# A change to a kernel

A Trainium2 kernel in raw Bass. Each change is traced through the code before it is run; then its result is given, and at the end why.

## The inputs

The reference program's inputs, by name, type and shape:

~~~text
L0_attn_x: float32 [2, 1024, 128]
L0_attn_Wq: float32 [128, 128]
L0_attn_bq: float32 [128]
L0_attn_Wk: float32 [128, 128]
L0_attn_bk: float32 [128]
L0_attn_Wv: float32 [128, 128]
L0_attn_bv: float32 [128]
L0_attn_Wo: float32 [128, 128]
L0_attn_bo: float32 [128]
L0_attn_attn_scale: float32 [1]
L0_ffn_gate_weight: float32 [32, 128]
L0_ffn_e_score_correction_bias: float32 [32]
L0_ffn_experts_gate_up: float32 [32, 128, 128]
L0_ffn_experts_down: float32 [32, 128, 64]
L0_ffn_shared_gate_w: float32 [128, 128]
L0_ffn_shared_up_w: float32 [128, 128]
L0_ffn_shared_down_w: float32 [128, 128]
~~~

## The kernel

This version passes the check below. Parts that the changes do not touch are left out, as marked.

~~~python
import concourse.bass as bass
from concourse import mybir
from concourse.alu_op_type import AluOpType as ALU
from contextlib import ExitStack
P = 128
B, T, C = 2, 1024, 128
HEADS, D = 16, 8
CHUNK = 64
E, I, TOP_K = 32, 64, 6
N_GROUP, TOPK_GROUP = 8, 4
ROUTE_SCALE = 2.5
EPS = 1e-5
BANK = 512
NTOK = B * T
NT = NTOK // P
NC = NTOK // BANK
KT = T // P
HG = 4
GPB = HEADS // HG
NG = B * GPB
STRIP = P // HG
NS = 3
NPAIR = E // 2
WIDE_G = N_GROUP + 8 - TOPK_GROUP
WIDE_E = E + 8 - TOP_K
NU = NPAIR + 1
ROWS_QK = 48
MROW = 96
K_MAX = 72
K_EXP = MROW + 3
ONES = float.fromhex("0x1.007f000000000p+0")
def max_units():
    units = []
    for qt in range(KT - 1, -1, -1):
        n = T - P * qt
        for part, (k0, m) in enumerate([(P * qt, min(n, BANK)), (P * qt + BANK, n - BANK)]):
            if m <= 0:
                continue
            per = BANK // m if BANK % m == 0 else 1
            for j in range(0, HG, per):
                units.append(([(j + a, qt, k0, m, a * m) for a in range(per)], m, part))
    return units
def exp_units():
    units = []
    for kt in range(KT - 1, -1, -1):
        n = P * (kt + 1)
        if n > BANK:
            per, stride = 1, 2 * BANK
        elif 2 * n > BANK:
            per, stride = 2, BANK
        else:
            per, stride = 4, n
        units += [(kt, j, per, stride) for j in range(0, HG, per)]
    return units
MAXU, EXPU = max_units(), exp_units()
NM = len(MAXU) + 1
NE = len(EXPU)
EXPS_UP_TO = {kt: sum(u[0] >= kt for u in EXPU) for kt in range(KT)}
PIECE = 256
PIECES = [(kt, c0) for kt in range(KT - 1, -1, -1) for c0 in range(0, P * (kt + 1), PIECE)]
NV = len(PIECES)
PIECES_UP_TO = {kt: sum(p[0] >= kt for p in PIECES) for kt in range(KT)}
UPPER_DONE = PIECES_UP_TO[KT // 2]
HALF = KT // 2
PLACE = {kt: ((KT - 1 - kt) % 2, 0) if kt >= HALF else ((HALF - 1 - kt) // 2, (HALF - 1 - kt) % 2 * BANK)
         for kt in range(KT)}
PLACE_FROM = {kt: (0, kt + 2) if kt >= HALF else (0, HALF + 1 - PLACE[kt][0]) for kt in range(KT - 2)}
PLACE_FROM.update({KT - 1: (-1, HALF - 2), KT - 2: (-1, 0)})
QUAD = 4
TAIL = ([("out", 0, t) for t in range(QUAD)] + [("turn", 0, 0), ("proj", 0, 0)]
        + [("out", 1, t) for t in range(QUAD)] + [("turn", 1, 0), ("x1T", 0, 0), ("proj", 1, 0), ("logit", 0, 0),
                                                  ("x1T", 1, 0), ("logit", 1, 0), ("comb", 0, 0), ("comb", 1, 0)])
COMB = TAIL.index(("comb", 0, 0))
TAIL_AT = dict(zip([*range(1, 15), 19, 21, 31, 32], range(len(TAIL))))
NORM_AT = (8, 15)
ROUTER_AT, ROUTER_SLICES = 22, 8
LAST = -3e38
def attention_order():
    ev, mm, vv = ([(g, n) for g in range(NG) for n in range(k)] for k in (NE, NM, NV))
    hop, rows_latency, load = 240, 5500, 6000
    LEAD = 1.5
# ... lines 82 to 89 left out
    def run_act(until):
        nonlocal act
        while act_todo:
            what, g, n, ready, cost = min(act_todo, key=lambda a: max(a[3], act))
            start = max(ready, act)
            if start > until:
                return
            act_todo.remove((what, g, n, ready, cost))
            act = start + cost
            act_order.append((what, g, n))
            {"x": x_done, "c": copied, "t": {}}[what][g, n] = act + hop
    def ready_e():
        k = i["e"]
        g, n = ev[k]
        kt = EXPU[n][0]
        out = max(m_done.get((g, NM - 1), 1e18) + rows_latency, x_done.get(ev[k - 2], 1e18) if k >= 2 else 0)
        pg, pk = PLACE_FROM[kt]
        if g + pg >= 0:
            pg += g
            out = max(out, v_done.get((pg, PIECES_UP_TO[pk] - 1), 1e18) - 300)
        return out
    def ready_m():
        k = i["m"]
        g, n = mm[k]
        if k / NM - i["e"] / NE > LEAD and i["e"] < len(ev):
            return 1e18
        out = m_done.get(mm[k - 2], 1e18) if k >= 2 else 0
        if n == NM - 1:
            out = max(out, m_done[g, n - 1] + 2 * hop)
        if g >= NS:
            out = max(out, e_done.get((g - NS, NE - 1), 1e18) + load)
        return out
    def ready_v():
        g, n = vv[i["v"]]
        kt, c0 = PIECES[n]
        out = x_done.get((g, EXPS_UP_TO[kt] - 1), 1e18) + (1200 if n + 1 == PIECES_UP_TO[kt] else 0)
        if kt == KT - 1:
            out = max(out, copied.get((g - 1, c0 // BANK), 1e18))
        return out
    def ready_t():
        return tail_ready if i["m"] == len(mm) else 1e18
    while any(i[k] < len(s) for k, s in streams.items()):
        run_act(t)
        ready = [(f(), rank, k) for rank, (k, f, s) in enumerate(
            (("t", ready_t, tt), ("m", ready_m, mm), ("e", ready_e, ev), ("v", ready_v, vv))) if i[k] < len(s)]
# ... lines 135 to 183 left out
def build(nc, a, out):
    f32, bf16, f32r = mybir.dt.float32, mybir.dt.bfloat16, mybir.dt.float32r
    ACT, AX = mybir.ActivationFunctionType, mybir.AxisListType
    ctx = ExitStack()
    with ctx:
        def sb(name, shape, dt):
            return ctx.enter_context(nc.sbuf_tensor(name, shape, dt))
        def sem(name):
            return ctx.enter_context(nc.semaphore(name))
# ... lines 193 to 202 left out
        w_raw = sb("w_raw", [P, 2, 3 * P], f32)
        w_hi, w_lo = (sb(n, [P, NU, 3 * P], f32r) for n in ("w_hi", "w_lo"))
        x = sb("x", [P, NT, C], f32)
        Vg = sb("Vg", [P, 2, KT, HG, STRIP], f32)
        rows_q = sb("rows_q", [P, NS, HG * T], bf16)
        rows_k = sb("rows_k", [P, NS, HG * T], bf16)
        mx = sb("mx", [P, 2, HG, KT], f32)
        mh = sb("mh", [HG * KT, 3, P], bf16)
        mr = sb("mr", [HG * KT, P], f32)
        oT = sb("oT", [P, NG, T], f32)
        rec = sb("rec", [P, 2, HEADS], f32)
        stats = sb("stats", [P, NT, 6], f32)
        mv = sb("mv", [P, NT, 2], f32)
        ve, half, rstd = (sb(n, [P, NT], f32) for n in ("ve", "half", "rstd"))
        csum, cs2 = sb("csum", [P, KT], f32), sb("cs2", [P, KT], f32)
        with ExitStack() as early:
            def first(name, shape, dt):
                return early.enter_context(nc.sbuf_tensor(name, shape, dt))
            xT, V = first("xT", [P, NTOK], f32), first("V", [P, NT, C], f32)
            wq, wk, wv, bvr = (first(n, [P, C], f32) for n in ("wq", "wk", "wv", "bvr"))
            first("filler", [P, 4 * C], f32)
            probs = first("probs", [P, 2, HG * T], f32)
        x1hi, x1lo = (sb(n, [P, NTOK], f32r) for n in ("x1hi", "x1lo"))
        att, attT = (sb(n, [P, QUAD * C], f32) for n in ("att", "attT"))
        sg, au, hh, moT = (sb(n, [P, 2, BANK], f32) for n in ("sg", "au", "hh", "moT"))
        hhi, hlo = (sb(n, [P, 2, BANK], f32r) for n in ("hhi", "hlo"))
        yy = sb("yy", [P, 2, QUAD, C], f32)
        q32 = oT[:, 0, :].rearrange("p (s n) -> p s n", s=2)
        r32 = oT[:, 1, :].rearrange("p (s n) -> p s n", s=2)
        parts = oT[:, 2:8, :].rearrange("p a b -> p (a b)").bitcast(bf16).rearrange("p (s h n) -> p s h n", h=3,
                                                                                    n=BANK)
        work = oT[:, 0:GPB, :].rearrange("p a b -> p (a b)")
        at = [0]
        def piece_of(n):
            at[0] += n
            return work[:, at[0] - n:at[0]]
        sc, sfc, comb, ex = (piece_of(KT * E) for _ in range(4))
        comb3 = comb.rearrange("p (t e) -> p t e", e=E)
        gs, g_rest = (piece_of(KT * WIDE_G).rearrange("p (t g) -> p t g", g=WIDE_G) for _ in range(2))
        msk, rest = (piece_of(KT * WIDE_E).rearrange("p (t e) -> p t e", e=WIDE_E) for _ in range(2))
        keep = piece_of(KT * N_GROUP).rearrange("p (t g) -> p t g", g=N_GROUP)
        g8, m8 = (piece_of(KT * 8).rearrange("p (t k) -> p t k", k=8) for _ in range(2))
        combT = rows_q[0:E, NS - 1, :].bitcast(f32)
        comb_rows = rows_k[:, NS - 1, :].bitcast(f32).rearrange("p (s t) -> p s t", t=BANK)
        CB = HG * T // 2 // BANK
        ps = ctx.enter_context(nc.psum_tensor("ps", [P, 8 * BANK], f32))
        def bank(n, cols=BANK, at=0):
            return ps[:, n * BANK + at:n * BANK + at + cols]
        wq_loaded = sem("wq_loaded")
        proj_loaded = sem("proj_loaded")
        xT_loaded = [sem(f"xT_loaded_{n}") for n in range(NC)]
        ones_set = sem("ones_set")
        attn_consts_loaded = sem("attn_consts_loaded")
        tail_consts_loaded = sem("tail_consts_loaded")
        comb_stored = [sem(f"comb_stored_{n}") for n in range(NC)]
        comb_rows_loaded = [sem(f"comb_rows_loaded_{n}") for n in range(CB)]
        unit_loaded = [sem("unit_loaded_0"), sem("unit_loaded_1")]
        bq_scaled = sem("bq_scaled")
        proj_done = sem("proj_done")
        proj_copied = sem("proj_copied")
        split_steps = sem("split_steps")
        parts_ready = sem("parts_ready")
        parts_stored = [sem("parts_stored_0"), sem("parts_stored_1")]
        v_projected = sem("v_projected")
# ... lines 267 to 300 left out
        comb_by_expert = sem("comb_by_expert")
        gates_ready, ups_ready = sem("gates_ready"), sem("ups_ready")
        silu_ready = sem("silu_ready")
        gated_ready = sem("gated_ready")
        hidden_ready = sem("hidden_ready")
        hidden_high = sem("hidden_high")
        hidden_low = sem("hidden_low")
        down_done = sem("down_done")
        sum_copied = sem("sum_copied")
        sum_by_token = sem("sum_by_token")
        y_summed = sem("y_summed")
        y_ready = sem("y_ready")
        squares_masked = sem("squares_masked")
        out_stored = [sem("out_stored_0"), sem("out_stored_1")]
        tail_read = [sem("tail_read_6"), sem("tail_read_7")]
        scr = a["scratch"]
        def pairs(i):
            return i - (i + NU - 1) // NU
        def wait_read(eng, i):
            if i % NU:
                eng.wait_ge(gated_ready, pairs(i + 1))
            else:
                eng.wait_ge(hidden_ready, i + 1)
        TOP = 6 + NM % 2
        FIRST_BANKS = (6, 7, 0, 1)
        def max_bank(g, n):
            return FIRST_BANKS[n % len(FIRST_BANKS)] if g == 0 else 6 + n % 2
        ACC, BACK = 6, 7
        BACK_AT = {34: 0, 39: 1, 55: 2}
        SUM_AT = {at + 2: n for at, n in BACK_AT.items()}
        STORE_AT = {at + 9: n for at, n in SUM_AT.items() if n < NC - 2}
        ROOT_AT = {NORM_AT[0] + 1: (2, 2 * QUAD), NORM_AT[1] + 1: (3, 3 * QUAD),
                   **{at + 2: (4 + n, QUAD * n) for at, n in SUM_AT.items()}, NC * NU: (7, 3 * QUAD)}
        def tail_bank(b, k):
            which = k % 2 if b == 0 else 1
            return tail_read[which], bank(6 + which)
        def tail_count(b, k):
            return k // 2 + 1 if b == 0 else len(TAIL) // 2 + k + 1
        def wait_step(eng, b, k):
            eng.wait_ge(tail_bank(b, k)[0], tail_count(b, k))
        pe_order, act_order, masks_before, _ = attention_order()
        block = ctx.enter_context(nc.Block())
        @block.sync
        def _(sp):
            def load_chunk(n):
                sp.dma_start(xT[:, n * BANK:(n + 1) * BANK],
                             a["xT"][:, n * BANK:(n + 1) * BANK]).then_inc(xT_loaded[n], 16)
# ... lines 348 to 360 left out
            def load_rows(g):
# ... lines 362 to 364 left out
                s = g % NS
                for which, dst, reps in ((0, rows_q, None), (1, rows_k, 3)):
                    part = scr[which, b, :, r, :].rearrange("h (d j) t -> h d (j t)", d=D)
                    if reps is None:
# ... lines 369 to 372 left out
                    for at, n, src in spans:
                        sp.dma_start(dst[at:at + n, s, :], src).then_inc(rows_loaded[s], 16)
            for n in range(2 * NC):
                q_or_k, n4 = n % 2, n // 2
# ... lines 377 to 392 left out
            def load_unit(u):
                if u >= 2:
                    sp.wait_ge(unit_split_steps, 2 * (u - 1))
                sp.dma_start(w_raw[:, u % 2, :], a["unitT"][:, u, :]).then_inc(unit_loaded[u % 2], 16)
            def store_max(g):
                s = g % NS
                sp.wait_ge(max_split, g + 1)
                for h in range(3):
                    sp.dma_start(rows_q[MROW + h:MROW + h + 1, s, :], mh[:, h, :]).then_inc(max_rows_loaded[s], 16)
            def store_output(n):
                sp.wait_ge(y_ready, QUAD * (n + 1))
                sp.dma_start(out[n * BANK:(n + 1) * BANK, :].rearrange("(t p) c -> p t c", p=P),
                             yy[:, n % 2, :, :]).then_inc(out_stored[n % 2], 16)
# ... lines 406 to 416 left out
            for n in range(NC):
                sp.wait_ge(comb_stored[n], 16)
                for u in range(NPAIR):
# ... lines 420 to 425 left out
                    for e in range(2):
                        sp.dma_start(comb_rows[e * I:(e + 1) * I, p % CB, :],
                                     a["weights"][2 * u + e:2 * u + e + 1, n * BANK:(n + 1) * BANK]
                                     .to_broadcast([I, BANK])).then_inc(comb_rows_loaded[p % CB], 16)
            store_output(NC - 2)
            store_output(NC - 1)
# ... lines 432 to 434 left out
        def _(pool):
            for s in range(1, NS):
                pool.memset(rows_q[0:MROW, s, :].bitcast(f32), 0.0).then_inc(slots_cleared, 1)
                pool.memset(rows_k[0:MROW, s, :].bitcast(f32), 0.0).then_inc(slots_cleared, 1)
                pool.wait_ge(slots_cleared, 3 * s - 1)
                pool.memset(rows_k[MROW:P, s, :].bitcast(f32), ONES).then_inc(slots_cleared, 1)
                pool.wait_ge(slots_cleared, 3 * s)
            pool.memset(half[:, :], -0.5).then_inc(consts_set, 1)
# ... lines 443 to 446 left out
            def values(g):
                pool.wait_ge(v_ready, 2 * (g // GPB + 1))
                if g >= 2:
                    pool.wait_ge(values_used, NV * (g - 1))
                c0 = (g % GPB) * STRIP
                src = V[:, (g // GPB) * KT:(g // GPB + 1) * KT, c0:c0 + STRIP]
                pool.tensor_copy(Vg[:, g % 2, :, :, 0:D],
                                 src.rearrange("p k (j d) -> p k j d", d=D)).then_inc(values_ready, 1)
                pool.wait_ge(values_ready, g + 1)
            def mask(g, kt):
                pool.wait_ge(exps_ready, NE * g + EXPS_UP_TO[kt])
                slot, c = PLACE[kt]
                v = probs[:, slot, :].rearrange("p (j t) -> p j t", j=HG)
                first_chunk = v[0:CHUNK, :, c + kt * P:c + (kt + 1) * P].rearrange("p j (c t) -> p j c t", c=2)
                second_chunk = v[CHUNK:P, :, c + kt * P + CHUNK:c + (kt + 1) * P]
# ... lines 462 to 468 left out
            def split_unit(u):
                pool.wait_ge(unit_loaded[u % 2], 16 * (u // 2 + 1))
                pool.tensor_copy(w_hi[:, u, :], w_raw[:, u % 2, :]).then_inc(unit_split_steps, 1)
                pool.wait_ge(unit_split_steps, 2 * u + 1)
                pool.tensor_tensor(w_lo[:, u, :], w_raw[:, u % 2, :], w_hi[:, u, :],
                                   ALU.subtract).then_inc(unit_split_steps, 1)
                pool.wait_ge(unit_split_steps, 2 * u + 2)
            def root(n, at, k):
                pool.wait_ge(var_ready, n + 1)
                pool.tensor_tensor(rstd[:, at:at + k], ve[:, at:at + k], half[:, at:at + k],
                                   ALU.pow).then_inc(rstd_ready, 1)
                pool.wait_ge(rstd_ready, n + 1)
            values(0)
            pool.wait_ge(tail_consts_loaded, 16 * 5)
            pool.tensor_tensor(x[:, :, :], x[:, :, :], bob[:, :].unsqueeze(1).to_broadcast([P, NT, C]),
                               ALU.add).then_inc(x_biased, 1)
            pool.wait_ge(x_biased, 1)
            u = 0
            for g in range(NG):
                for kt in range(KT - 1, -1, -1):
                    mask(g, kt)
                    for q in range(2):
                        if KT * g + KT - kt == masks_before[q]:
                            root(q, q * QUAD, QUAD)
                    if kt == KT - 2 and g + 1 < NG:
                        values(g + 1)
                    if kt in (6, 5, 4) and u < NU:
                        split_unit(u)
                        u += 1
            def low_part(i):
                pool.wait_ge(hidden_high, i + 1)
                if i >= 2:
                    pool.wait_ge(down_done, i - 1)
                pool.tensor_tensor(hlo[:, i % 2, :], hh[:, i % 2, :], hhi[:, i % 2, :],
                                   ALU.subtract).then_inc(hidden_low, 1)
            for i in range(NC * NU):
                if i in ROOT_AT:
                    n, at_ = ROOT_AT[i]
                    root(n, at_, QUAD)
                low_part(i)
            root(*ROOT_AT[NC * NU], QUAD)
        @block.scalar
        def _(act):
            act.wait_ge(proj_loaded, 64)
            act.activation(bqs[:, :], bq[:, :], ACT.Copy, scale=scale[:, 0:1]).then_inc(bq_scaled, 1)
            act.wait_ge(bq_scaled, 1)
            for n in range(2 * NC):
                act.wait_ge(proj_done, n + 1)
                if n >= 2:
                    act.wait_ge(parts_ready, n - 1)
                how = dict(scale=scale[:, 0:1], bias=bqs[:, 0:1]) if n % 2 == 0 else dict(bias=bk[:, 0:1])
                act.activation(q32[:, n % 2, :], bank(n % 2), ACT.Identity, **how).then_inc(proj_copied, 1)
                act.activation(parts[:, n, 0, :], bank(n % 2), ACT.Identity, **how).then_inc(proj_copied, 1)
            for n in range(NC):
                act.wait_ge(v_projected, n + 1)
                act.copy(V[:, 4 * n:4 * n + 4, :], bank(2 + n).rearrange("p (t c) -> p t c", c=C)).then_inc(v_ready, 1)
            def exponentials(g, n):
                kt, j, per, stride = EXPU[n]
# ... lines 527 to 529 left out
                if g + pg >= 0:
                    act.wait_ge(values_used, NV * (g + pg) + PIECES_UP_TO[pk])
                slot, c = PLACE[kt]
                src = ps[:, (n % 2) * 2 * BANK:(n % 2 + 1) * 2 * BANK]
                if per > 1:
                    src = src[:, 0:per * stride].rearrange("p (j n) -> p j n", j=per)[:, :, 0:cols]
                    dst = probs[:, slot, :].rearrange("p (j n) -> p j n", j=HG)[:, j:j + per, c:c + cols]
                else:
                    src = src[:, 0:cols]
                    dst = probs[:, slot, j * T + c:j * T + c + cols]
                act.activation(dst, src, ACT.Exp).then_inc(exps_ready, 1)
            def copy_output(g, h):
                act.wait_ge(values_used, NV * g + (UPPER_DONE if h else NV))
                act.copy(oT[:, g, h * BANK:(h + 1) * BANK], bank(4 + h)).then_inc(output_copied[h], 1)
            def tail_step(b, k):
                kind, q, _ = TAIL[k]
                n, (o, src) = 2 * b + q, tail_bank(b, k)
                if kind == "turn":
                    act.wait_ge(out_by_channel, n + 1)
                    act.copy(attT[:, :], src).then_inc(o, 1)
                elif kind == "x1T":
                    act.wait_ge(x1_by_channel, n + 1)
                    if n == 0:
                        act.wait_ge(values_ready, NG)
                    act.copy(x1hi[:, n * BANK:(n + 1) * BANK], src).then_inc(x1_high, 1)
                elif kind == "logit":
                    act.wait_ge(logits_ready, n + 1)
                    if n == 2:
                        act.wait_ge(comb_ready, 1)
                    first, second = ex[:, 0:QUAD * E], ex[:, QUAD * E:]
                    if q == 0:
                        act.copy(first, src[:, 0:QUAD * E]).then_inc(o, 1)
                    else:
                        act.activation(second, src[:, 0:QUAD * E], ACT.Exp, scale=-1.0).then_inc(o, 1)
                        k0 = TAIL.index(("logit", 0, 0))
                        act.wait_ge(tail_bank(b, k0)[0], tail_count(b, k0))
                        act.activation(first, first, ACT.Exp, scale=-1.0).then_inc(first_exps, 1)
                elif kind == "comb":
                    act.wait_ge(comb_by_expert, n + 1)
                    cols = slice(n * BANK, (n + 1) * BANK)
                    act.copy(combT[:, cols], src[0:E, :]).then_inc(o, 1)
                    act.wait_ge(o, tail_count(b, k))
                    act.dma_start(a["weights"][:, cols], combT[:, cols]).then_inc(comb_stored[n], 16)
            for kind, g, n in act_order:
                if kind == "x":
                    exponentials(g, n)
                elif kind == "c":
                    copy_output(g, n)
                else:
                    tail_step(g, n)
            def expert_sum(n):
                act.wait_ge(down_done, NU * (n + 1))
                if n >= 2:
                    act.wait_ge(sum_by_token, n - 1)
                act.copy(moT[:, n % 2, :], bank(ACC)).then_inc(sum_copied, 1)
            def high_part(i):
                act.wait_ge(hidden_ready, i + 1)
                if i >= 2:
                    act.wait_ge(down_done, i - 1)
                act.copy(hhi[:, i % 2, :], hh[:, i % 2, :]).then_inc(hidden_high, 1)
            for i in range(NC * NU + 1):
                if i >= NU and i % NU == 2:
                    expert_sum(i // NU - 1)
                if i - 1 in TAIL_AT:
                    tail_step(1, TAIL_AT[i - 1])
                if i < NC * NU:
                    act.wait_ge(gates_ready, i + 1)
                    if i >= 2:
                        wait_read(act, i - 2)
                    act.activation(sg[:, i % 2, :], bank(i % 2), ACT.Silu).then_inc(silu_ready, 1)
                if COMB + i < len(TAIL):
                    tail_step(0, COMB + i)
                if i >= 1:
                    high_part(i - 1)
            expert_sum(NC - 1)
        @block.vector
        def _(dve):
            dve.memset(ones[:, :], 1.0).then_inc(ones_set, 1)
            dve.memset(rows_q[0:MROW, 0, :].bitcast(f32), 0.0).then_inc(slot0_cleared, 1)
            dve.memset(rows_k[0:MROW, 0, :].bitcast(f32), 0.0).then_inc(slot0_cleared, 1)
            dve.memset(rows_k[MROW:P, 0, :].bitcast(f32), ONES).then_inc(slot0_cleared, 1)
            for n in range(2 * NC):
                s = n % 2
                dve.wait_ge(proj_copied, 2 * n + 2)
                dve.tensor_tensor(r32[:, s, :], q32[:, s, :], parts[:, n, 0, :], ALU.subtract).then_inc(split_steps, 1)
                dve.wait_ge(split_steps, 2 * n + 1)
                dve.tensor_copy(parts[:, n, 1, :], r32[:, s, :]).then_inc(split_steps, 1)
                dve.wait_ge(split_steps, 2 * n + 2)
                dve.tensor_tensor(parts[:, n, 2, :], r32[:, s, :], parts[:, n, 1, :],
                                  ALU.subtract).then_inc(parts_ready, 1)
            def maxima(g):
                for n, (cells, m, part) in enumerate(MAXU):
                    j, qt = cells[0][:2]
                    per = len(cells)
                    dve.wait_ge(max_scores, NM * g + n + 1)
                    src = bank(max_bank(g, n), per * m).rearrange("p (j m) -> p j m", j=per)
                    dve.tensor_reduce(mx[:, part, j:j + per, qt], src, AX.X, ALU.max).then_inc(max_read, 1)
                wide = KT - BANK // P
# ... lines 628 to 630 left out
                if g >= 1:
                    dve.wait_ge(max_rows_loaded[(g - 1) % NS], 48 * ((g - 1) // NS + 1))
                top = bank(TOP, P)[0:HG * KT, :]
                dve.wait_ge(max_scores, NM * (g + 1))
                dve.tensor_scalar(mh[:, 0, :], top, -1.0, None, ALU.mult).then_inc(max_split_steps, 1)
# ... lines 636 to 650 left out
            def steps_before(n):
                steps[0] += n
                return steps[0] - n
            def output(b, k):
# ... lines 655 to 659 left out
                dve.wait_ge(sums_inverted, t + 1)
                if i == 0 and t:
                    dve.wait_ge(out_by_channel, 2 * b + q)
                if t == 0:
# ... lines 664 to 667 left out
            def residual(b, k):
                n, (done, src) = 2 * b + TAIL[k][1], tail_bank(b, k)
                dve.wait_ge(projected, n + 1)
                quad = x[:, QUAD * n:QUAD * (n + 1), :]
                dve.tensor_tensor(quad, src.rearrange("p (t c) -> p t c", c=C), quad, ALU.add).then_inc(done, 1)
            def statistics(b, k):
                n, (done, _) = 2 * b + TAIL[k][1], tail_bank(b, k)
                dve.wait_ge(done, tail_count(b, k))
                for t in range(QUAD * n, QUAD * (n + 1)):
                    dve.bn_stats(stats[:, t, :], x[:, t, :]).then_inc(stats_ready, 1)
            def aggregate(n, before):
                dve.wait_ge(stats_ready, before + QUAD)
                for t in range(QUAD * n, QUAD * (n + 1)):
                    dve.bn_aggr(mv[:, t, :], stats[:, t, :]).then_inc(moments_ready, 1)
                dve.wait_ge(moments_ready, before + QUAD)
                quad = slice(QUAD * n, QUAD * (n + 1))
                dve.tensor_scalar(ve[:, quad], mv[:, quad, 1], EPS, None, ALU.add).then_inc(var_ready, 1)
            def first_norm(n, before):
                dve.wait_ge(rstd_ready, before + 1)
                for t in range(QUAD * n, QUAD * (n + 1)):
                    dve.tensor_scalar(x[:, t, :], x[:, t, :], mv[:, t, 0:1], rstd[:, t:t + 1],
                                      ALU.subtract, ALU.mult).then_inc(x1_normed, 1)
            def x1_low(b, k):
                n, (done, src) = 2 * b + TAIL[k][1], tail_bank(b, k)
                dve.wait_ge(x1_high, n + 1)
                cols = slice(n * BANK, (n + 1) * BANK)
                dve.tensor_tensor(x1lo[:, cols], src, x1hi[:, cols], ALU.subtract).then_inc(done, 1)
# ... lines 695 to 763 left out
            def tail(b, at):
                k = TAIL_AT.get(at - 1)
                if k is not None and TAIL[k][0] == "out":
                    output(b, k)
                elif k is not None and TAIL[k][0] == "proj":
                    residual(b, k)
                elif k is not None and TAIL[k][0] == "x1T":
                    x1_low(b, k)
                for q, first_at in enumerate(NORM_AT):
# ... lines 773 to 784 left out
            def second_sum(n):
                dve.wait_ge(sum_by_token, n + 1)
                if n >= 2:
                    dve.wait_ge(out_stored[n % 2], 16 * (n // 2))
                dve.tensor_tensor(yy[:, n % 2, :, :], bank(BACK).rearrange("p (t c) -> p t c", c=C),
                                  x[:, QUAD * n:QUAD * (n + 1), :], ALU.add).then_inc(y_summed, 1)
            def second_norm(n, step):
                if step == 0:
                    second_sum(n)
                elif step == 1:
                    dve.wait_ge(y_summed, n + 1)
                    for t in range(QUAD * n, QUAD * (n + 1)):
                        dve.bn_stats(stats[:, t, :], yy[:, n % 2, t % QUAD, :]).then_inc(stats_ready, 1)
                elif step == 2:
                    aggregate(n, QUAD * (4 + n))
                else:
                    dve.wait_ge(rstd_ready, (4 + n) + 1)
                    for t in range(QUAD * n, QUAD * (n + 1)):
                        y = yy[:, n % 2, t % QUAD, :]
                        dve.tensor_scalar(y, y, mv[:, t, 0:1], rstd[:, t:t + 1], ALU.subtract,
                                          ALU.mult).then_inc(y_ready, 1)
            for i in range(NC * NU):
                n, u = i // NU, i % NU
                if i < ROUTER_AT + ROUTER_SLICES:
                    tail(1, i)
                for first_at, m in SUM_AT.items():
                    if i - first_at in (0, 1, 2, 4):
                        second_norm(m, i - first_at)
                dve.wait_ge(silu_ready, i + 1)
                dve.wait_ge(ups_ready, i + 1)
                if i >= 2:
                    dve.wait_ge(hidden_low, i - 1)
                if u:
                    dve.tensor_tensor(au[:, i % 2, :], bank(2 + i % 2), sg[:, i % 2, :],
                                      ALU.mult).then_inc(gated_ready, 1)
                    dve.wait_ge(gated_ready, pairs(i + 1))
                    p = NPAIR * n + u - 1
                    dve.wait_ge(comb_rows_loaded[p % CB], 32 * (p // CB + 1))
                    dve.tensor_tensor(hh[:, i % 2, :], comb_rows[:, p % CB, :], au[:, i % 2, :],
                                      ALU.mult).then_inc(hidden_ready, 1)
                else:
                    dve.tensor_tensor(hh[:, i % 2, :], bank(2 + i % 2), sg[:, i % 2, :],
                                      ALU.mult).then_inc(hidden_ready, 1)
            for step in (0, 1, 2, 4):
                second_norm(NC - 1, step)
        @block.tensor
        def _(pe):
            pe.wait_ge(wq_loaded, 16)
            for n in range(2 * NC):
                if n == 1:
                    pe.wait_ge(proj_loaded, 64)
                if n % 2 == 0:
                    pe.wait_ge(xT_loaded[n // 2], 16)
                if n >= 2:
                    pe.wait_ge(proj_copied, 2 * (n - 1))
                n4 = n // 2
                pe.matmul(bank(n % 2), (wq, wk)[n % 2][:, :], xT[:, n4 * BANK:(n4 + 1) * BANK],
                          start=True, stop=True).then_inc(proj_done, 1)
            pe.wait_ge(attn_consts_loaded, 16 * 5)
            pe.wait_ge(ones_set, 1)
            for n in range(NC):
                for t in range(4):
                    tt = 4 * n + t
                    pe.matmul(bank(2 + n, P, t * P), xT[:, tt * P:(tt + 1) * P], wv[:, :],
                              start=True, stop=False)
                    mm = pe.matmul(bank(2 + n, P, t * P), ones[0:1, :], bvr[0:1, :], start=False, stop=True)
                mm.then_inc(v_projected, 1)
            def max_unit(g, n):
                s = g % NS
                if n == 0:
                    pe.wait_ge(rows_loaded[s], 96 * (g // NS + 1))
                if g == 0 and n == 2:
                    pe.wait_ge(proj_copied, 4 * NC)
                turn = len(FIRST_BANKS) if g == 0 else 2
                if n >= turn and n < NM - 1:
                    pe.wait_ge(max_read, (NM - 1) * g + n + 1 - turn)
                elif g >= 1 and n == 0:
                    pe.wait_ge(max_read, (NM - 1) * g)
                elif g >= 1:
                    pe.wait_ge(max_split_steps, 3 * g - 1)
                if n == NM - 1:
                    pe.wait_ge(max_joined, g + 1)
                    pe.transpose(bank(TOP, P)[0:HG * KT, :], mx[:, 0, :, :].rearrange("p j q -> p (j q)"),
                                 ident[:, :]).then_inc(max_scores, 1)
                    return
                cells, _, part = MAXU[n]
                for j, qt, k0, m, at in cells:
                    q = rows_q[0:K_MAX, s, j * T + qt * P:j * T + (qt + 1) * P]
                    mm = pe.matmul(bank(max_bank(g, n), m, at), q, rows_k[0:K_MAX, s, j * T + k0:j * T + k0 + m],
                                   start=True, stop=part == 1)
                    if part == 0:
                        mm = pe.matmul(bank(max_bank(g, n), P, at), identb[:, :], mask_qk[:, :], start=False,
                                       stop=True)
                mm.then_inc(max_scores, 1)
            def exp_unit(g, n):
                s = g % NS
                kt, j0, per, stride = EXPU[n]
                if n == 0:
                    pe.wait_ge(rows_loaded[s], 96 * (g // NS + 1))
                    pe.wait_ge(max_rows_loaded[s], 48 * (g // NS + 1))
                if g == 0 and n == 1:
                    pe.wait_ge(v_ready, NC)
                if NE * g + n >= 2:
                    pe.wait_ge(exps_ready, NE * g + n - 1)
                cols = P * (kt + 1)
                for a_ in range(per):
                    j = j0 + a_
                    base = (n % 2) * 2 * BANK + a_ * stride
                    k = rows_k[0:K_EXP, s, j * T + kt * P:j * T + (kt + 1) * P]
                    for c0 in range(0, cols, BANK):
                        m = min(BANK, cols - c0)
# ... lines 896 to 899 left out
            def values(g, n):
# ... lines 901 to 908 left out
                m = min(PIECE, P * (kt + 1) - c0)
                slot, c = PLACE[kt]
                for j in range(HG):
                    mm = pe.matmul(ps[STRIP * j:STRIP * (j + 1), 4 * BANK + c0:4 * BANK + c0 + m],
                                   Vg[:, g % 2, kt, j, :], probs[:, slot, j * T + c + c0:j * T + c + c0 + m],
                                   start=kt == KT - 1 and c0 % BANK == 0, stop=n + 1 in (UPPER_DONE, NV),
                                   tile_position=(0, STRIP * j), skip_group_check=True)
                mm.then_inc(values_used, 1)
            def tail_step(b, k):
                kind, q, i = TAIL[k]
                n, (done, dst) = 2 * b + q, tail_bank(b, k)
                if b == 0 and k < 2:
                    pe.wait_ge(*((max_read, (NM - 1) * NG) if k == 0 else (max_split_steps, 3 * NG - 1)))
                else:
                    pe.wait_ge(done, tail_count(b, k) - 1)
                if kind == "out":
                    if q == 0 and i == 0:
                        for h in range(2):
                            pe.wait_ge(output_copied[h], GPB * (b + 1))
                    t = QUAD * q + i
                    for g in range(GPB):
                        mm = pe.transpose(dst[:, g * P:(g + 1) * P], oT[:, b * GPB + g, t * P:(t + 1) * P],
                                          ident[:, :])
                    mm.then_inc(out_by_token, 1)
                elif kind == "turn":
                    last = TAIL.index(("out", q, QUAD - 1))
                    wait_step(pe, b, last)
                    wait_step(pe, b, last - 1)
                    for t in range(QUAD):
                        mm = pe.transpose(dst[:, t * P:(t + 1) * P], att[:, t * C:(t + 1) * C], ident[:, :])
                    mm.then_inc(out_by_channel, 1)
                elif kind == "proj":
                    wait_step(pe, b, TAIL.index(("turn", q, 0)))
                    for t in range(QUAD):
                        mm = pe.matmul(dst[:, t * P:(t + 1) * P], attT[:, t * P:(t + 1) * P], wo[:, :],
                                       start=True, stop=True)
                    mm.then_inc(projected, 1)
                elif kind == "x1T":
                    pe.wait_ge(x1_normed, QUAD * (n + 1))
                    for t in range(QUAD):
                        mm = pe.transpose(dst[:, t * P:(t + 1) * P], x[:, QUAD * n + t, :], ident[:, :])
                    mm.then_inc(x1_by_channel, 1)
                elif kind == "logit":
                    wait_step(pe, b, TAIL.index(("x1T", q, 0)))
                    pe.wait_ge(gate_split, 2)
                    for t in range(QUAD):
                        cols = slice((QUAD * n + t) * P, (QUAD * n + t + 1) * P)
                        o = dst[:, t * E:(t + 1) * E]
                        pe.matmul(o, x1hi[:, cols], gate_hi[:, :], start=True, stop=False)
                        pe.matmul(o, x1hi[:, cols], gate_lo[:, :], start=False, stop=False)
                        mm = pe.matmul(o, x1lo[:, cols], gate_hi[:, :], start=False, stop=True)
                    mm.then_inc(logits_ready, 1)
                else:
                    pe.wait_ge(comb_ready, b + 1)
                    for t in range(QUAD):
                        mm = pe.transpose(dst[0:E, t * P:(t + 1) * P], comb3[:, QUAD * q + t, :], ident[:, :])
                    mm.then_inc(comb_by_expert, 1)
            def up(i):
                n, u = i // NU, i % NU
                cols = slice(n * BANK, (n + 1) * BANK)
                for half_, dst, ready in ((0, bank(i % 2), gates_ready), (1, bank(2 + i % 2), ups_ready)):
                    if i >= 2 and half_ == 0:
                        pe.wait_ge(silu_ready, i - 1)
                    if i >= 2 and half_ == 1:
                        wait_read(pe, i - 2)
                    w = slice(half_ * P, (half_ + 1) * P)
                    pe.matmul(dst, w_hi[:, u, w], x1hi[:, cols], start=True, stop=False)
                    pe.matmul(dst, w_hi[:, u, w], x1lo[:, cols], start=False, stop=False)
                    pe.matmul(dst, w_lo[:, u, w], x1hi[:, cols], start=False, stop=True).then_inc(ready, 1)
            for kind, g, n in pe_order:
                if kind == "e":
                    exp_unit(g, n)
                elif kind == "m":
                    max_unit(g, n)
                elif kind == "v":
                    i = n - (NV - 3)
                    if g == NG - 1 and i in (0, 1):
                        if i == 0:
                            pe.wait_ge(unit_split_steps, 2 * NU)
                            pe.wait_ge(exps_ready, NE * NG)
                        up(i)
                    values(g, n)
                else:
                    tail_step(g, n)
            def down(i):
                n, u = i // NU, i % NU
                pe.wait_ge(hidden_low, i + 1)
                if u == 0 and n >= 1:
                    pe.wait_ge(sum_copied, n)
                w = slice(2 * P, 3 * P)
                pe.matmul(bank(ACC), w_hi[:, u, w], hhi[:, i % 2, :], start=u == 0, stop=False)
                pe.matmul(bank(ACC), w_lo[:, u, w], hhi[:, i % 2, :], start=False, stop=False)
                pe.matmul(bank(ACC), w_hi[:, u, w], hlo[:, i % 2, :], start=False,
                          stop=u == NU - 1).then_inc(down_done, 1)
            def back(n):
                pe.wait_ge(sum_copied, n + 1)
                if n == 0:
                    wait_step(pe, 1, TAIL.index(("comb", 1, 0)))
                else:
                    pe.wait_ge(y_summed, n)
                for t in range(QUAD):
                    mm = pe.transpose(bank(BACK, P, t * P), moT[:, n % 2, t * P:(t + 1) * P], ident[:, :])
                mm.then_inc(sum_by_token, 1)
            for k in range(COMB, len(TAIL)):
                tail_step(0, k)
            for h in range(2):
                pe.wait_ge(output_copied[h], NG)
            for i in range(NC * NU + 2):
                if 2 <= i < NC * NU:
                    up(i)
                if i in BACK_AT:
                    back(BACK_AT[i])
                if i >= 2:
                    down(i - 2)
                if i in TAIL_AT:
                    tail_step(1, TAIL_AT[i])
            back(NC - 1)
def kernel(**inputs):
    import numpy as np
    import ml_dtypes
    import concourse.bacc as bacc
    from concourse import mybir as mb
    from concourse.bass_utils import run_bass_kernel_spmd as run
    v = {k: np.asarray(a) for k, a in inputs.items()}
    def by_depth(w):
        return w.reshape(GPB, HG, D, -1).transpose(0, 2, 1, 3).reshape(C, -1)
    gate_up = v["L0_ffn_experts_gate_up"].reshape(NPAIR, 2, 2, I, C).transpose(4, 0, 2, 1, 3).reshape(C, NPAIR, 2 * P)
    shared = np.concatenate([v["L0_ffn_shared_gate_w"].T, v["L0_ffn_shared_up_w"].T], 1)[:, None, :]
    down = v["L0_ffn_experts_down"].reshape(NPAIR, 2, C, I).transpose(1, 3, 0, 2).reshape(P, NPAIR, C)
    tokens = v["L0_attn_x"].reshape(NTOK, C)
    at = np.arange(P)
    qb, kb = (at // CHUNK * CHUNK)[:, None], (at // CHUNK * CHUNK)[None, :]
    masked = (qb >= kb) & (at[None, :] - at[:, None] - 2 * (kb - qb) >= 1)
    mask = np.where(masked, np.float32(-3e38), np.float32(0)).astype(ml_dtypes.bfloat16)
    arrays = {
# ... lines 1044 to 1050 left out
        "unitT": np.concatenate([np.concatenate([shared, gate_up], 1),
                                 np.concatenate([v["L0_ffn_shared_down_w"].T[:, None, :], down], 1)], 2),
        "ident": np.eye(P, dtype=np.float32), "ident_bf16": np.eye(P, dtype=ml_dtypes.bfloat16),
        "mask_qk": mask,
    }
    nc = bacc.Bacc("TRN2", target_bir_lowering=False, num_devices=1)
    feeds, a = {}, {}
    for name, array in arrays.items():
        array = np.ascontiguousarray(array)
        feeds[f"in_{name}"] = array
        a[name] = nc.dram_tensor(f"in_{name}", array.shape, mb.dt.from_np(array.dtype), kind="ExternalInput").ap()
    a["scratch"] = nc.dram_tensor("scratch", (2, B, 3, C, T), mb.dt.bfloat16).ap()
    a["weights"] = nc.dram_tensor("weights", (E, NTOK), mb.dt.float32).ap()
    out = nc.dram_tensor("out", (NTOK, C), mb.dt.float32, kind="ExternalOutput").ap()
# ... lines 1065 to 1068 left out
~~~

## The check

Each version is built for the chip and then run in the instruction-level simulator with its race detector on. The run must end, and the outputs must be finite and agree with the reference within bounds. A version can fail by a data race, a semaphore race, a deadlock, NaN or inf, wrong values, a read of memory that it has not written, or a refusal by the build. The simulator fills memory that was never written with NaN and refuses most reads of bytes that still belong to an earlier tile.

## Change 1, to the kernel above

~~~diff
--- before.py
+++ after.py
@@ -24,6 +24,7 @@
 WIDE_G = N_GROUP + 8 - TOPK_GROUP
 WIDE_E = E + 8 - TOP_K
 NU = NPAIR + 1
+AHEAD = 3
 ROWS_QK = 48
 MROW = 96
 K_MAX = 72
@@ -224,8 +225,8 @@
             probs = first("probs", [P, 2, HG * T], f32)
         x1hi, x1lo = (sb(n, [P, NTOK], f32r) for n in ("x1hi", "x1lo"))
         att, attT = (sb(n, [P, QUAD * C], f32) for n in ("att", "attT"))
-        sg, au, hh, moT = (sb(n, [P, 2, BANK], f32) for n in ("sg", "au", "hh", "moT"))
-        hhi, hlo = (sb(n, [P, 2, BANK], f32r) for n in ("hhi", "hlo"))
+        moT = sb("moT", [P, 2, BANK], f32)
+        hhi, hlo = (sb(n, [P, AHEAD, BANK], f32r) for n in ("hhi", "hlo"))
         yy = sb("yy", [P, 2, QUAD, C], f32)
         q32 = oT[:, 0, :].rearrange("p (s n) -> p s n", s=2)
         r32 = oT[:, 1, :].rearrange("p (s n) -> p s n", s=2)
@@ -245,6 +246,8 @@
         combT = rows_q[0:E, NS - 1, :].bitcast(f32)
         comb_rows = rows_k[:, NS - 1, :].bitcast(f32).rearrange("p (s t) -> p s t", t=BANK)
         CB = HG * T // 2 // BANK
+        sg, au, hh = (rows[:, slot, 0:2 * AHEAD * BANK].bitcast(f32).rearrange("p (s t) -> p s t", t=BANK)
+                      for rows, slot in ((rows_q, 0), (rows_k, 0), (rows_q, 1)))
         ps = ctx.enter_context(nc.psum_tensor("ps", [P, 8 * BANK], f32))
         def bank(n, cols=BANK, at=0):
             return ps[:, n * BANK + at:n * BANK + at + cols]
@@ -326,7 +329,7 @@
         def max_bank(g, n):
             return FIRST_BANKS[n % len(FIRST_BANKS)] if g == 0 else 6 + n % 2
         ACC, BACK = 6, 7
-        BACK_AT = {34: 0, 39: 1, 55: 2}
+        BACK_AT = {34: 0, 39: 1, 56: 2}
         SUM_AT = {at + 2: n for at, n in BACK_AT.items()}
         STORE_AT = {at + 9: n for at, n in SUM_AT.items() if n < NC - 2}
         ROOT_AT = {NORM_AT[0] + 1: (2, 2 * QUAD), NORM_AT[1] + 1: (3, 3 * QUAD),
@@ -497,9 +500,9 @@
                         u += 1
             def low_part(i):
                 pool.wait_ge(hidden_high, i + 1)
-                if i >= 2:
-                    pool.wait_ge(down_done, i - 1)
-                pool.tensor_tensor(hlo[:, i % 2, :], hh[:, i % 2, :], hhi[:, i % 2, :],
+                if i >= AHEAD:
+                    pool.wait_ge(down_done, i - AHEAD + 1)
+                pool.tensor_tensor(hlo[:, i % AHEAD, :], hh[:, i % AHEAD, :], hhi[:, i % AHEAD, :],
                                    ALU.subtract).then_inc(hidden_low, 1)
             for i in range(NC * NU):
                 if i in ROOT_AT:
@@ -584,19 +587,19 @@
                 act.copy(moT[:, n % 2, :], bank(ACC)).then_inc(sum_copied, 1)
             def high_part(i):
                 act.wait_ge(hidden_ready, i + 1)
-                if i >= 2:
-                    act.wait_ge(down_done, i - 1)
-                act.copy(hhi[:, i % 2, :], hh[:, i % 2, :]).then_inc(hidden_high, 1)
+                if i >= AHEAD:
+                    act.wait_ge(down_done, i - AHEAD + 1)
+                act.copy(hhi[:, i % AHEAD, :], hh[:, i % AHEAD, :]).then_inc(hidden_high, 1)
             for i in range(NC * NU + 1):
-                if i >= NU and i % NU == 2:
+                if i >= NU and i % NU == AHEAD:
                     expert_sum(i // NU - 1)
                 if i - 1 in TAIL_AT:
                     tail_step(1, TAIL_AT[i - 1])
                 if i < NC * NU:
                     act.wait_ge(gates_ready, i + 1)
-                    if i >= 2:
-                        wait_read(act, i - 2)
-                    act.activation(sg[:, i % 2, :], bank(i % 2), ACT.Silu).then_inc(silu_ready, 1)
+                    if i >= AHEAD:
+                        wait_read(act, i - AHEAD)
+                    act.activation(sg[:, i % AHEAD, :], bank(2 * (i % AHEAD)), ACT.Silu).then_inc(silu_ready, 1)
                 if COMB + i < len(TAIL):
                     tail_step(0, COMB + i)
                 if i >= 1:
@@ -812,18 +815,18 @@
                         second_norm(m, i - first_at)
                 dve.wait_ge(silu_ready, i + 1)
                 dve.wait_ge(ups_ready, i + 1)
-                if i >= 2:
-                    dve.wait_ge(hidden_low, i - 1)
+                if i >= AHEAD:
+                    dve.wait_ge(hidden_low, i - AHEAD + 1)
                 if u:
-                    dve.tensor_tensor(au[:, i % 2, :], bank(2 + i % 2), sg[:, i % 2, :],
+                    dve.tensor_tensor(au[:, i % AHEAD, :], bank(2 * (i % AHEAD) + 1), sg[:, i % AHEAD, :],
                                       ALU.mult).then_inc(gated_ready, 1)
                     dve.wait_ge(gated_ready, pairs(i + 1))
                     p = NPAIR * n + u - 1
                     dve.wait_ge(comb_rows_loaded[p % CB], 32 * (p // CB + 1))
-                    dve.tensor_tensor(hh[:, i % 2, :], comb_rows[:, p % CB, :], au[:, i % 2, :],
+                    dve.tensor_tensor(hh[:, i % AHEAD, :], comb_rows[:, p % CB, :], au[:, i % AHEAD, :],
                                       ALU.mult).then_inc(hidden_ready, 1)
                 else:
-                    dve.tensor_tensor(hh[:, i % 2, :], bank(2 + i % 2), sg[:, i % 2, :],
+                    dve.tensor_tensor(hh[:, i % AHEAD, :], bank(2 * (i % AHEAD) + 1), sg[:, i % AHEAD, :],
                                       ALU.mult).then_inc(hidden_ready, 1)
             for step in (0, 1, 2, 4):
                 second_norm(NC - 1, step)
@@ -966,11 +969,12 @@
             def up(i):
                 n, u = i // NU, i % NU
                 cols = slice(n * BANK, (n + 1) * BANK)
-                for half_, dst, ready in ((0, bank(i % 2), gates_ready), (1, bank(2 + i % 2), ups_ready)):
-                    if i >= 2 and half_ == 0:
-                        pe.wait_ge(silu_ready, i - 1)
-                    if i >= 2 and half_ == 1:
-                        wait_read(pe, i - 2)
+                pair = 2 * (i % AHEAD)
+                for half_, dst, ready in ((0, bank(pair), gates_ready), (1, bank(pair + 1), ups_ready)):
+                    if i >= AHEAD and half_ == 0:
+                        pe.wait_ge(silu_ready, i - AHEAD + 1)
+                    if i >= AHEAD and half_ == 1:
+                        wait_read(pe, i - AHEAD)
                     w = slice(half_ * P, (half_ + 1) * P)
                     pe.matmul(dst, w_hi[:, u, w], x1hi[:, cols], start=True, stop=False)
                     pe.matmul(dst, w_hi[:, u, w], x1lo[:, cols], start=False, stop=False)
@@ -996,9 +1000,9 @@
                 if u == 0 and n >= 1:
                     pe.wait_ge(sum_copied, n)
                 w = slice(2 * P, 3 * P)
-                pe.matmul(bank(ACC), w_hi[:, u, w], hhi[:, i % 2, :], start=u == 0, stop=False)
-                pe.matmul(bank(ACC), w_lo[:, u, w], hhi[:, i % 2, :], start=False, stop=False)
-                pe.matmul(bank(ACC), w_hi[:, u, w], hlo[:, i % 2, :], start=False,
+                pe.matmul(bank(ACC), w_hi[:, u, w], hhi[:, i % AHEAD, :], start=u == 0, stop=False)
+                pe.matmul(bank(ACC), w_lo[:, u, w], hhi[:, i % AHEAD, :], start=False, stop=False)
+                pe.matmul(bank(ACC), w_hi[:, u, w], hlo[:, i % AHEAD, :], start=False,
                           stop=u == NU - 1).then_inc(down_done, 1)
             def back(n):
                 pe.wait_ge(sum_copied, n + 1)
@@ -1013,13 +1017,13 @@
                 tail_step(0, k)
             for h in range(2):
                 pe.wait_ge(output_copied[h], NG)
-            for i in range(NC * NU + 2):
+            for i in range(NC * NU + AHEAD):
                 if 2 <= i < NC * NU:
                     up(i)
                 if i in BACK_AT:
                     back(BACK_AT[i])
-                if i >= 2:
-                    down(i - 2)
+                if i >= AHEAD:
+                    down(i - AHEAD)
                 if i in TAIL_AT:
                     tail_step(1, TAIL_AT[i])
             back(NC - 1)
~~~

### Trace

1. The diff, in its order.
   - `AHEAD = 3` is a new constant.
   - `sg, au, hh` stop being `sb` buffers; `moT` stays; `hhi`, `hlo` grow from 2 to 3 slots.
   - `sg`, `au`, `hh` become f32 views of `rows_q` slot 0, `rows_k` slot 0 and `rows_q` slot 1.
   - `BACK_AT` moves 55 to 56, which moves `SUM_AT` and `ROOT_AT` for n = 2.
   - Pool `low_part`, ACT `high_part`, the Silu step and the DVE gate step use modulo 3, with waits 3 back.
   - `expert_sum` is issued at `i % NU == AHEAD`.
   - Gate banks become `2 * (i % 3)`, up banks one more: 0/1, 2/3, 4/5.
   - PE `up` and `down` use modulo 3; `down` lags by 3; the loop runs to `NC * NU + 3`.

2. Constants: NC = 4, NU = 17, so 68 units; NG = 8, NS = 3, CB = 4, NV = 20. A rows slot holds 4096 bf16, 8192 bytes. `0:2 * AHEAD * BANK` is 3072 bf16, giving 1536 f32, three slots of 512. The view stays in its slot and starts at a multiple of 8192 bytes, so f32 alignment holds. All three start at partition 0, so the DVE operands share a quadrant. `combT` and `comb_rows` are slot NS-1 = 2, disjoint from slots 0 and 1.

3. Can `sg`, `au` or `hh` overwrite query or key rows still needed? Slot 0 last serves g = 6 and slot 1 serves g = 7. Readers are PE matmuls in `max_unit` and `exp_unit`; DMA writers are waited by `rows_loaded` and `max_rows_loaded` (for g = 7, 48 * 3 = 144). Before `up(0)` PE does `pe.wait_ge(exps_ready, NE * NG)`, so every exponential is finished and its matmuls too. ACT writes `sg[0]` only after `gates_ready` 1; DVE writes `hh[0]` after `silu_ready` 1 and `ups_ready` 1. The reads all precede. The Pool and DVE memsets of these slots lie upstream of the same matmuls by way of the row loads, whose exact waits are left out; the matmuls also depend on those contents. Partitions 99 to 127 of `rows_q` have no printed earlier use.

4. The buffers after the `early` stack overlay it. Relative bytes per partition: xT 0-8192, V 8192-16384, four weights to 18432, filler to 20480, probs 20480-53248. x1hi, x1lo, att, attT again fill 0-20480, unchanged. New: moT 20480-24576, hhi to 30720, hlo to 36864, yy to 40960. All moved names lie over `probs`, and space shrinks.

5. Could `hhi` now land on probs still being read by `values(7, 17..19)`? `up(0)` precedes `values(7, 17)`, so `gates_ready` alone is insufficient. However the ACT expert loop starts after the whole `act_order` loop, including `copy_output(7, 0)`, which waits `values_used` at NV * 7 + NV = 160. PE later demands `output_copied[h]` at NG, so those copies must be in that list. Thus every write to `sg`, `hhi`, `moT` follows the last probs read; `hlo` follows `hidden_high`, `yy` follows `sum_by_token`. Closed.

6. Banks 4 and 5 are new for the expert pipeline and held the attention output. The first user is `up(2)`, 2 * 2 = 4 and 5. `up(0)` and `up(1)`, issued among the last values, take 0/1 and 2/3, whose exponentials are read. `up(2)` is in the final loop, after `pe.wait_ge(output_copied[h], NG)` for both halves. ACT's reads of both banks are finished. Banks 6 and 7 stay with ACC, BACK and the tail.

7. Slot reuse, i = 3. PE gate bank 0: `silu_ready` at 1, from Silu(0). Up bank 1: `wait_read(pe, 0)`, where 0 % 17 = 0 gives `hidden_ready` 1, the op reading bank 1. ACT `sg[0]`: the same. DVE `hh[0]`: `hidden_low` 1, meaning low(0) has read it, and high(0) came before low(0). `hhi[0]` and `hlo[0]`: `down_done` 1.
   Middle, i = 20: `wait_read(17)` takes the `hidden_ready` 18 branch. i = 21: 18 takes `gated_ready` at pairs(19) = 19 - 2 = 17, the count of gated units in 0..18. Correct. `au` at i = 4 overwrites unit 1, consumed before `hidden_low` 2. Last, i = 67: `silu_ready` 65 covers unit 64, slot 1. Each wait is exactly three back.

8. Does ACC at bank 6 still wait for the batch 0 tail? `down(0)` is now at PE i = 3 and waits `hidden_low` 1, which needs `high_part(0)` at ACT i = 1, after `tail_step(0, COMB)` at ACT i = 0, the bank 6 reader. The Trainium skill (PSUM) says to guard by bank and quadrant; this chain does.

9. Deadlock in steady state. PE i runs `up(i)` needing Silu(i-3) and DVE unit i-3, then `down(i-3)` needing high(i-3) at ACT i-2. ACT i needs `up(i)` and, in `high_part(i-1)`, `down_done` i-3, meaning down(i-4), at PE i-1. DVE i needs low(i-3). Pool i needs high(i) at ACT i+1. All but the last point to the same or an earlier trip; the last points one trip ahead, but DVE i and PE i need only low(i-3), so no cycle forms.
   Tail steps: PE i can wait for DVE to begin iteration i, hence DVE i-1 complete: up(i-1), Silu(i-1), low(i-4). No later PE work is needed.

10. Sums. `expert_sum` falls at ACT i = 20, 37, 54 and waits `down_done` 17, 34, 51; down(16), down(33), down(50) are at PE 19, 36, 53. `down(17)` at PE 20 needs `sum_copied` 1 from ACT 20, which precedes any gate wait there. The x1T step PE issues at 19 is taken by ACT 20 after that sum; PE's logit at 21 is later. `back(0)` at 34 needs the comb step from ACT 33; `back(1)` at 39 needs the sum of ACT 37 and `y_summed` 1 from DVE 36; `back(2)` at 56 needs ACT 54 and `y_summed` 2 from DVE 41.

11. The moved n = 2 norm: second_sum at DVE 58, statistics 59, aggregate 60, norm 62. Pool `root(6)` at 60 waits `var_ready` 7, supplied at the start of DVE 60, which needs only low(56) from DVE 59. DVE 62 needs `rstd_ready` 7 from Pool 60. `STORE_AT` takes only n < 2, so 45 and 50 stand.

12. End: PE loop i = 70 runs down(67). ACT i = 68 runs high(67), then `expert_sum(3)` waits `down_done` 68. `back(3)` waits `y_summed` 3 from DVE 58. Pool's last root follows unit 67. Nothing is left unissued.

13. Router, part of the tail, and SP's comb-row lines are left out; printed counters `hidden_ready` and `gated_ready` keep their meaning, and DVE's read waits on `comb_rows_loaded` are unchanged.

14. No fault was found. The riskiest accesses are `up(2)` into banks 4 and 5, closed by `pe.wait_ge(output_copied[h], NG)`, and `hh` over the g = 7 rows, closed by `pe.wait_ge(exps_ready, NE * NG)`. The forecast is a pass, with residual risk in the omitted lines.

Verdict before the run: it passes the check (chance of passing: 90 in 100).

### Result

The version passed the check. It also gave the right result on a Trainium2 chip.

## Why change 1 passed

A near version deadlocked:

~~~text
DeadlockException: Deadlock detected!
simulate(): machine quiescent with 42 timeline(s) still parked — deadlock:
  core 0 I-1720: parked on SemWait { wait: SyncWait { sync_type: semaphore, id: 167, ant_name: Some("gates_ready"), wait_mode: sem_ge_imm, wait_value: Some(4), wait_reg: None }, receive_overhead_ns: 4 }
  core 0 I-222: parked on SemWait { wait: SyncWait { sync_type: semaphore, id: 171, ant_name: Some("hidden_ready"), wait_mode: sem_ge_imm, wait_value: Some(3), wait_reg: None }, receive_overhead_ns: 0 }
[cut]
~~~

From that version to this one:

~~~diff
--- before.py
+++ after.py
@@ -1018,6 +1018,6 @@
             for h in range(2):
                 pe.wait_ge(output_copied[h], NG)
-            for i in range(2, NC * NU + AHEAD):
-                if i < NC * NU:
+            for i in range(NC * NU + AHEAD):
+                if 2 <= i < NC * NU:
                     up(i)
                 if i in BACK_AT:
~~~

The place that could most easily have broken is the final TensorE loop. `for i in range(NC * NU + AHEAD)` starts at 0 although `2 <= i < NC * NU` leaves `up(0)` and `up(1)` to the attention order. Trip 1 carries other work: `TAIL_AT` maps 1 to step 0, so `if i in TAIL_AT` issues `tail_step(1, 0)`, the first "out" transposes of batch 1.

The near version starts at 2 and drops that step. At trip 2, `tail_step(1, 1)` does `pe.wait_ge(done, tail_count(b, k) - 1)`: the count is 9 + 1 + 1 = 11, so it waits for 10, the DVE's reading of step 0. The DVE enters `output` for step 0 at its trip 2 and likely parks there on `out_by_token` (its wait is left out). `hidden_ready` then stays at 2, and TensorE never reaches `up(3)`. The message fits: `gates_ready` 4 is the Silu of unit 3, and `hidden_ready` 3 is unit 2. The second waiter is likely the SP queue reloading a combine row; those lines are left out. The rule comes from the code: every wait needs its increment to be issued.

The three-deep rotation holds through waits three units back, `output_copied` before banks 4 and 5, and `exps_ready` before the reused rows.

The trace in hindsight. The forecast was right. Steps 3 to 8 close the memory and bank risks, and steps 9 and 10 close the waits. The near version's fault was not tested as such: step 9 takes every batch 1 tail step as issued, and step 12 checks the end of the loop but not trip 1, which carries `tail_step(1, 0)`.

Step 11 is false in "needs only low(56) from DVE 59": that trip also waits for `silu_ready` 60, `ups_ready` 60 and a loaded combine row. The order still holds, since none of these needs Pool's `root` at 60.

Step 13 leaned on left-out lines; the pass settles in the simulator that they fit, and the right result on the chip adds one run there.

To carry over. When a software pipeline's loop bounds or depth change, list everything each early trip issues, including steps keyed by a table such as `TAIL_AT`, and match each to the wait that counts it.
